# A change to a kernel

A Trainium2 kernel in raw Bass. Each change is traced through the code before it is run; then its result is given, and at the end why.

## The inputs

From the reference program:

~~~python
kernel_name = 'mk_vit_tower_d1_tok_img256_r4_b56edf'
~~~

The reference program's inputs, by name, type and shape:

~~~text
x: float32 [8, 64, 128, 64]
L0_tok_W: float32 [64, 1152]
L0_attn_w_qkv: float32 [64, 1536]
L0_attn_w_out: float32 [512, 64]
L0_attn_b_out: float32 [64]
L0_ffn_router_w1: float32 [64, 32]
L0_ffn_router_b1: float32 [32]
L0_ffn_router_w2: float32 [32, 6]
L0_ffn_router_b2: float32 [6]
L0_ffn_expert_w1: float32 [6, 64, 64]
L0_ffn_expert_b1: float32 [6, 64]
L0_ffn_expert_w2: float32 [6, 64, 64]
L0_ffn_expert_b2: float32 [6, 64]
L0_ffn_expert_w3: float32 [6, 64, 64]
L0_ffn_expert_b3: float32 [6, 64]
~~~

## The kernel

This version passes the check below. Parts that the changes do not touch are left out, as marked.

~~~python
from contextlib import ExitStack
import numpy as np
import concourse.bass as bass
from concourse import mybir
F32 = mybir.dt.float32
F32R = mybir.dt.float32r
ALU = mybir.AluOpType
ACT = mybir.ActivationFunctionType
AX = mybir.AxisListType
B, C, T, V = 8, 64, 128, 64
PATCH, STRIDE = 16, 8
NP = (T + STRIDE - PATCH) // STRIDE + 1
FREQ = PATCH // 2 + 1
D = 64
TOK = V * NP
P = 128
NT = TOK // P
CH = 512
NK = CH // P
H = 8
E = 6
PAIRS = E // 2
UNITS = PAIRS * 2
RH = 32
EPS = 1e-5
CG = 4
FOLD_K = CG * 2 * FREQ
WROWS = 32
FOLD_PARTS = (("fold", PATCH * CG), ("wfold", C // CG * D))
FIRST_PARTS = (("ident", P), ("wkv", 2 * H * D))
HEADS_PARTS = (("wqT", 4 * D), ("wo", 4 * D))
REST_PARTS = (("w1", E * D), ("w2", PAIRS * P), ("w3", PAIRS * D), ("rw1", P), ("b_out", D),
              ("b1", PAIRS), ("b2", PAIRS), ("rb1", 1), ("rw2", E), ("rb2", E),
              ("b3", D), ("sel", PAIRS * P), ("lower", E * E), ("halves", 2))
def width(parts):
    return sum(w for _, w in parts)
def columns(parts, name):
    start = 0
    for part, w in parts:
        if part == name:
            return slice(start, start + w)
        start += w
class Count:
    def __init__(self, register, scale, offset):
        self.register, self.scale, self.offset = register, scale, offset
    def __add__(self, n):
        return Count(self.register, self.scale, self.offset + n)
    def __sub__(self, n):
        return self + -n
    def __mul__(self, n):
        return Count(self.register, self.scale * n, self.offset * n)
    __rmul__ = __mul__
def value(n):
    return n.register * n.scale + n.offset if isinstance(n, Count) else n
def drain(i):
    return not isinstance(i, Count) and i >= B - 1
def last_step(i):
    return not isinstance(i, Count) and i == B
def constants():
# ... lines 60 to 76 left out
    return {
        "fold": as_f32(fold, FOLD_K, PATCH * CG),
        "ident": np.eye(P, dtype=np.float32),
        "sel": as_f32(sel, 2 * WROWS, PAIRS * P),
        "lower": as_f32(np.broadcast_to(lower, (P, E, E)), P, E * E),
        "halves": as_f32(halves, 2 * WROWS, 2),
    }
def build(nc, x, fold_in, first_in, heads_in, rest_in, out):
    with ExitStack() as ctx:
        def sb(name, shape, dt=F32):
            return ctx.enter_context(nc.sbuf_tensor(name, shape, dt))
        def sem(name):
            return ctx.enter_context(nc.semaphore(name))
        bank = [ctx.enter_context(nc.psum_tensor(f"bank{n}", [P, CH], F32)) for n in range(8)]
# ... lines 91 to 97 left out
        def z1_ps(u, last_batch):
            return bank[3] if last_batch and u % 3 == 2 else f_ps[u % 3]
        def z2_ps(u, i):
            return bank[0] if drain(i) and u % 2 else bank[5]
        def wb_ps(u, i):
            if last_step(i):
                return (bank[6], bank[1], bank[4], bank[2], bank[3], bank[6])[u]
            return bank[1] if drain(i) and u % 2 else bank[6]
        def outturn_ps(i):
            return bank[2] if drain(i) else bank[6]
        fold_all = sb("fold_all", [FOLD_K, width(FOLD_PARTS)])
        first_all = sb("first_all", [P, width(FIRST_PARTS)])
# ... lines 110 to 119 left out
        w1_sb = rest("w1")
        w2_sb = rest("w2").rearrange("p (q f) -> p q f", q=PAIRS)
        w3_sb = rest("w3").rearrange("p (q o) -> p q o", q=PAIRS)
        b1_sb, b2_sb = rest("b1"), rest("b2")
        b3_sb = rest_all[0:2 * WROWS, columns(REST_PARTS, "b3")]
# ... lines 125 to 130 left out
        halves_sb = rest_all[0:2 * WROWS, columns(REST_PARTS, "halves")]
        taps_sb = sb("taps_sb", [2 * PATCH * CG, CH])
        tap = sb("tap", [P, 2, 4, D])
        wkv_h = sb("wkv_h", [P, 2 * H, D], F32R)
        wkv_l = sb("wkv_l", [P, 2 * H, D], F32R)
        wmean = sb("wmean", [P, 2 * H])
        wkvT = sb("wkvT", [P, 2, 4, D])
        qkT = sb("qkT", [P, 4, 2, D])
        vo = sb("vo", [P, 2, 4, D])
        w1_h = sb("w1_h", [P, E * D], F32R)
        w1_l = sb("w1_l", [P, E * D], F32R)
        b3_h = sb("b3_h", [2 * WROWS, D], F32R)
        b3_l = sb("b3_l", [2 * WROWS, D])
        b3_hm = sb("b3_hm", [2 * WROWS, D])
        b3_st = sb("b3_st", [2 * WROWS, P], F32R)
        rw1_h = sb("rw1_h", [P, P], F32R)
        rw1_l = sb("rw1_l", [P, P], F32R)
        sel_r = sb("sel_r", [2 * WROWS, PAIRS * P], F32R)
        xt_first = sb("xt_first", [P, NP + 1, 4, V])
        xt = sb("xt", [P, NP + 1, 4, V])
        hT = sb("hT", [P, CH])
        h_tok = sb("h_tok", [P, NT, D])
        h_bias = sb("h_bias", [P, NT, D])
        xn = sb("xn", [P, NT, D])
        xn_split = sb("xn_split", [P, NT, 2 * D], F32R)
        xnT = sb("xnT", [P, 2 * CH], F32R)
        squares = [sb(f"squares{n}", [P, 2 * H, D]) for n in range(4)]
        sumsq = sb("sumsq", [P, NT, 2 * H])
        variance = sb("variance", [P, NT, 2 * H])
        varprod = sb("varprod", [P, NT, H])
        stdprod = sb("stdprod", [P, NT, H])
        rstd_kv = sb("rstd_kv", [P, NT, H])
        scaled = [sb(f"scaled{n}", [P, H, D]) for n in range(4)]
        moment = sb("moment", [P, CH])
        u_sb = sb("u_sb", [P, 4, D])
        g_h = sb("g_h", [P, D], F32R)
        g_l = sb("g_l", [P, D], F32R)
        h2 = sb("h2", [P, NT, D])
        h2_keep = sb("h2_keep", [P, NT, D])
        f_tok = sb("f_tok", [P, NT, D])
        f_split = sb("f_split", [P, NT, 2 * D], F32R)
        fT = sb("fT", [P, 2 * CH], F32R)
        rhid = sb("rhid", [RH, 2 * CH])
        rt = {n: sb("rt_" + n, [P, NT, E]) for n in ("logit", "shifted", "exp", "prob", "rank",
                                                     "chosen", "shifted2", "exp2", "kept", "weight")}
        rs = {n: sb("rs_" + n, [P, NT]) for n in ("max", "sum", "rsum", "pmax", "sum2", "rsum2")}
        above = sb("above", [P, NT, E, E])
        equal = sb("equal", [P, NT, E, E])
        before = sb("before", [P, NT, E, E])
        outrank = sb("outrank", [P, NT, E, E])
        wsplit = sb("wsplit", [P, NT, WROWS], F32R)
        wT = sb("wT", [2 * WROWS, CH], F32R)
        hid1 = [sb(f"hid1_{u}", [P, CH]) for u in range(UNITS)]
        hid2 = [sb(f"hid2_{u}", [P, CH]) for u in range(UNITS)]
        hidw = [sb(f"hidw_{n}", [P, CH]) for n in range(4)]
        outT = sb("outT", [P, CH])
        out_sb = sb("out_sb", [P, 2, NK, D])
        lnst = {s: {n: sb(f"ln{s}_{n}", [P, NT] + ([6] if n == "stats" else []))
                    for n in ("stats", "diff", "m2", "diff2", "var", "std", "rstd", "mean")}
                for s in "ab"}
        centred = sb("centred", [P, NT, D])
        zeros = sb("zeros", [P, P])
        taps_dram = nc.dram_tensor("taps_dram", [PATCH, C, D], F32, kind="Internal").ap()
        fold_loaded = sem("fold_loaded")
        first_loaded = sem("first_loaded")
        heads_loaded = sem("heads_loaded")
        rest_loaded = sem("rest_loaded")
        taps_mul = sem("taps_mul")
        taps_copied = sem("taps_copied")
        taps_stored = sem("taps_stored")
        taps_loaded = sem("taps_loaded")
        prep = sem("prep")
        prep_turned = sem("prep_turned")
        prep_act = sem("prep_act")
# ... lines 205 to 230 left out
        h2_ready = sem("h2_ready")
        h2_kept = sem("h2_kept")
        lnb = sem("lnb")
        lnb_std = sem("lnb_std")
        f_turned = sem("f_turned")
        fT_ready = sem("fT_ready")
        rh_done = sem("rh_done")
        rh_ready = sem("rh_ready")
        logits_done = sem("logits_done")
        route = sem("route")
        route_exp = sem("route_exp")
        w_turned = sem("w_turned")
        wT_ready = sem("wT_ready")
        z1_done = sem("z1_done")
        hid1_ready = sem("hid1_ready")
        z2_done = sem("z2_done")
        wb_done = sem("wb_done")
        hid2_ready = sem("hid2_ready")
        hidw_ready = sem("hidw_ready")
        z3_done = sem("z3_done")
        outT_ready = sem("outT_ready")
        out_turned = sem("out_turned")
        out_ready = sem("out_ready")
        out_stored = sem("out_stored")
        WARMING = 5
        LN_VAR = NT + 5
        LN_NORMED = NT + 9
        LN_STEPS = LN_NORMED + 2
        ROUTE_STEPS = 20
        def wait(eng, s, count):
            if isinstance(count, Count) or count > 0:
                eng.wait_ge(s, value(count))
        def steps(eng, step):
            step(-2, True, False, False, False)
            step(-1, True, True, False, False)
            step(0, True, True, True, False)
            step(1, True, True, True, True)
            with eng.Fori(0, B - 4) as n:
                step(Count(n, 1, 2), True, True, True, True)
            step(B - 2, False, True, True, True)
            step(B - 1, False, False, True, True)
            step(B, False, False, False, True)
        def patches_of(b):
            return xt_first if not isinstance(b, Count) and b == 0 else xt
        def group(tile):
            return (tile % NK) * 2 + tile // NK
        block = ctx.enter_context(nc.Block())
        @block.sync
        def _(sp):
            def load_x(b, halves=(0, 1)):
                xt = patches_of(b)
                loaded = first_x_loaded if xt is xt_first else x_loaded
                b = value(b)
                for j in halves:
                    src = x[b, :, :, :].rearrange("c (m q) v -> c m (q v)", q=STRIDE)
                    sp.dma_start(xt[64 * j:64 * j + 64, 0:NP].rearrange("c m s v -> c m (s v)"),
                                 src[:, :, 4 * j * V:(4 * j + 4) * V]).then_inc(loaded, 16)
                    sp.dma_start(xt[64 * j:64 * j + 64, NP],
                                 x[b, :, T - 1, :].unsqueeze(1).broadcast_to([C, 4, V])
                                 ).then_inc(loaded, 16)
            sp.dma_start(fold_all[:, :], fold_in).then_inc(fold_loaded, 16)
            load_x(0, (0,))
            sp.wait_ge(taps_copied, 1)
            rows = PATCH * CG
            for n in range(2):
                sp.dma_start(taps_dram.rearrange("t (g n c) o -> n (t g) (c o)", g=CG, n=2)[n],
                             taps_sb[n * rows:(n + 1) * rows, :]).then_inc(taps_stored, 16)
            load_x(0, (1,))
            sp.wait_ge(taps_stored, 32)
            for j in range(2):
                sp.dma_start(tap[64 * j:64 * j + 64].rearrange("c h s o -> c (h s) o"),
                             taps_dram[8 * j:8 * j + 8].rearrange("t c o -> c t o")
                             ).then_inc(taps_loaded, 16)
            sp.dma_start(first_all[:, :], first_in).then_inc(first_loaded, 16)
            sp.dma_start(heads_all[:, :], heads_in).then_inc(heads_loaded, 16)
            sp.dma_start(rest_all[:, :], rest_in).then_inc(rest_loaded, 16)
            load_x(1)
            def step(i, do_t, do_a, do_b, do_c, more=True):
                if do_t and do_a and more:
                    sp.wait_ge(tok_done, value(i + 3))
                    load_x(i + 3)
                if do_c:
                    sp.wait_ge(out_ready, value(i))
                    for a in range(2):
                        dst = out[value(i - 1)].rearrange("(v c a k) o -> a v c (k o)", c=2, a=2, k=NK)
                        sp.dma_start(dst[a], out_sb[64 * a:64 * a + 64].rearrange(
                            "v c k o -> v c (k o)")).then_inc(out_stored, 16)
            step(-2, True, False, False, False)
            step(-1, True, True, False, False)
            step(0, True, True, True, False)
            step(1, True, True, True, True)
            with sp.Fori(0, B - 5) as n:
                step(Count(n, 1, 2), True, True, True, True)
            step(B - 3, True, True, True, True, more=False)
            step(B - 2, False, True, True, True)
            step(B - 1, False, False, True, True)
            step(B, False, False, False, True)
            sp.wait_ge(out_stored, 2 * 16 * B)
        @block.tensor
        def _(pe):
# ... lines 331 to 339 left out
            def turn_heads():
                pe.wait_ge(prep, 3)
                for kv in range(2):
                    for q in range(4):
                        last = pe.transpose(f_ps[2][:, (kv * 4 + q) * D:(kv * 4 + q + 1) * D],
                                            wkv[0:D, kv * H + 2 * q:kv * H + 2 * q + 2, :],
                                            ident_sb[0:D, 0:D])
                last.then_inc(prep_turned, 1)
# ... lines 348 to 376 left out
            def scaled_products(b):
                pe.wait_ge(moment_copied, value(b + 1))
                pe.wait_ge(squared, value(2 * NT * b + 2 * NT))
                for h in range(H):
                    last = pe.matmul(u_ps[64 * (h % 2):64 * (h % 2) + 64, (h // 2) * D:(h // 2 + 1) * D],
                                     moment[:, h * D:(h + 1) * D], vo[:, h % 2, h // 2, :],
                                     start=True, stop=True)
                last.then_inc(u_done, 1)
            def gate_matrix(b):
                pe.wait_ge(u_copied, value(b + 1))
                for q in range(4):
                    last = pe.matmul(g_ps[:, 0:D], qkT[:, q].rearrange("p c i -> p (c i)"),
                                     u_sb[:, q, :], start=(q == 0), stop=(q == 3))
                last.then_inc(g_done, 1)
            def attention(b):
                pe.wait_ge(g_split, value(2 * b + 2))
                for n in range(NT):
                    for g in (g_h, g_l):
                        last = pe.matmul(y_ps[:, group(n) * D:(group(n) + 1) * D],
                                         xnT[:, n * P:(n + 1) * P], g[:, :],
                                         start=(g is g_h), stop=(g is g_l))
                last.then_inc(y_done, 1)
            def step(i, do_t, do_a, do_b, do_c):
                t, a, b, c = i + 2, i + 1, i, i - 1
                def turn_h():
                    pe.wait_ge(hT_ready, value(a + 1))
                    wait(pe, squared, 2 * NT * a)
                    for k in range(NK):
                        last = pe.transpose(hturn_ps[:, k * P:(k + 1) * P], hT[:, k * P:(k + 1) * P],
                                            ident_sb[:, :])
                    last.then_inc(h_turned, 1)
                def turn_weights():
                    if not isinstance(c, Count) and c in (0, B - 1):
                        pe.wait_ge(route, ROUTE_STEPS * (c + 1))
                    for k in range(NK):
                        last = pe.transpose(wturn_ps[0:2 * WROWS, k * P:(k + 1) * P],
                                            wsplit[:, 2 * k:2 * k + 2, :].bitcast(F32), ident_sb[:, :])
                    last.then_inc(w_turned, 1)
                def first(u, c=c):
                    pair, ch = u // 2, u % 2
                    last_batch = drain(i) and c == b
                    if last_batch and u == 0:
                        pe.wait_ge(hid2_ready, UNITS * c - 1)
                    elif last_batch and u == 1:
                        pe.wait_ge(hidw_ready, UNITS * c - 1)
                    elif last_batch and u == 2:
                        pe.wait_ge(rh_ready, 2 * B)
                    elif u == 0:
                        wait(pe, hid2_ready, UNITS * c)
                    elif u == 1:
                        wait(pe, out_ready, c)
                    elif u == 2:
                        wait(pe, outT_ready, c)
                    else:
                        pe.wait_ge(hid1_ready, value(UNITS * c + u - 2))
                    for w in (w1_h, w1_l):
                        last = pe.matmul(z1_ps(u, last_batch)[:, :], w[:, pair * P:(pair + 1) * P],
                                         fT[:, ch * CH:(ch + 1) * CH],
                                         start=(w is w1_h), stop=(w is w1_l))
                    last.then_inc(z1_done, 1)
                def second(u, c=c):
                    if u < 2:
                        pe.wait_ge(hid1_ready, value(UNITS * c + 4))
                    if drain(i):
                        pe.wait_ge(hid2_ready, UNITS * c + max(u - 1, 0))
                    elif u > 0:
                        pe.wait_ge(hid2_ready, value(UNITS * c + u))
                    pe.matmul(z2_ps(u, i)[:, :], w2_sb[:, u // 2, :], hid1[u][:, :],
                              start=True, stop=True).then_inc(z2_done, 1)
                def spread(u):
                    pair, ch = u // 2, u % 2
                    if u == 0:
                        pe.wait_ge(hid1_ready, value(UNITS * c + 5))
                        pe.wait_ge(wT_ready, value(c + 1))
                    elif not last_step(i):
                        pe.wait_ge(hidw_ready, value(UNITS * c + (u - 1 if drain(i) else u)))
                    elif u == 3:
                        pe.wait_ge(out_ready, c)
                    elif u == 5:
                        pe.wait_ge(hidw_ready, UNITS * c + 1)
                    r = slice(WROWS * ch, WROWS * ch + 2 * E)
                    pe.matmul(wb_ps(u, i)[:, :], sel_r[r, pair * P:(pair + 1) * P], wT[r, :],
                              start=True, stop=True).then_inc(wb_done, 1)
                def third(pair):
                    if pair == 0:
                        pe.matmul(z3_ps[:, :], b3_st[:, :], wT[:, :], start=True, stop=False)
                    pe.wait_ge(hidw_ready, value(UNITS * c + 2 * pair + 2))
                    for ch in range(2):
                        pe.matmul(z3_ps[64 * ch:64 * ch + 64, :], w3_sb[:, pair, :],
                                  hidw[(2 * pair + ch) % 4][:, :], start=False,
                                  stop=(pair == PAIRS - 1)).then_inc(z3_done, 1)
                def turn_out():
                    pe.wait_ge(outT_ready, value(c + 1))
                    if drain(i):
                        pe.wait_ge(h2_ready, B)
                    for k in range(NK):
                        last = pe.transpose(outturn_ps(i)[:, k * P:(k + 1) * P], outT[:, k * P:(k + 1) * P],
                                            ident_sb[:, :])
                    last.then_inc(out_turned, 1)
                def turn_f():
                    pe.wait_ge(lnb, value(LN_STEPS * b + LN_STEPS))
                    if do_c:
                        pe.wait_ge(wT_ready, value(c + 1))
                    else:
                        pe.wait_ge(hT_ready, b + 3)
                    for ch in range(2):
                        for k in range(NK):
                            last = pe.transpose(fturn_ps[ch][:, k * P:(k + 1) * P],
                                                f_split[:, group(ch * NK + k), :].bitcast(F32),
                                                ident_sb[:, :])
                        last.then_inc(f_turned, 1)
                def router_hidden():
                    pe.wait_ge(fT_ready, value(2 * b + 2))
                    for ch in range(2):
                        for w in (rw1_h, rw1_l):
                            last = pe.matmul(rh_ps[ch][:, :], w[:, :], fT[:, ch * CH:(ch + 1) * CH],
                                             start=(w is rw1_h), stop=(w is rw1_l))
                        last.then_inc(rh_done, 1)
                def logits():
                    pe.wait_ge(rh_ready, value(2 * b + 2))
                    for n in range(NT):
                        last = pe.matmul(logit_ps[:, group(n) * 8:group(n) * 8 + E],
                                         rhid[:, n * P:(n + 1) * P], rw2_sb[:, :], start=True, stop=True)
                    last.then_inc(logits_done, 1)
                def turn_xn():
                    pe.wait_ge(lna, value(LN_STEPS * a + LN_STEPS))
                    if do_b:
                        pe.wait_ge(u_copied, value(b + 1))
                    for ch in range(2):
                        for k in range(NK):
                            last = pe.transpose(xturn_ps[ch][:, k * P:(k + 1) * P],
                                                xn_split[:, group(ch * NK + k), :].bitcast(F32),
                                                ident_sb[:, :])
                        last.then_inc(xn_turned, 1)
# ... lines 511 to 525 left out
                def moments(n, a=a):
                    if n == 0:
                        if do_b:
                            pe.wait_ge(route, value(ROUTE_STEPS * b + 1))
                    pe.wait_ge(scaled_ready, value(NT * a + n + 2))
                    for tile in (n, n + 1):
                        r = 64 * (tile % 2)
                        pe.matmul(moment_ps[r:r + 64, :], xn[:, group(tile), :], scaled[tile % 4][:, :, :],
                                  start=(n == 0), stop=(n == NT - 2)).then_inc(moment_done, 1)
# ... lines 535 to 556 left out
                if not do_b:
# ... lines 558 to 560 left out
                    tokens(t, 1)
                    pe.wait_ge(prep, PREP_STEPS)
                if do_b and not do_c:
                    moments(NT - 2, b)
# ... lines 565 to 684 left out
        def _(act):
            act.wait_ge(taps_mul, 1)
            nc.scalar.activation(taps_sb[:, :], f_ps[0][:, :], ACT.Copy).then_inc(taps_copied, 1)
            def copy_turned_heads():
                act.wait_ge(prep_turned, 1)
                nc.scalar.activation(wkvT[:, :, :, :], f_ps[2][:, :].rearrange(
                    "p (a q j) -> p a q j", a=2, q=4), ACT.Copy).then_inc(prep_act, 1)
            def copy_heads():
                act.wait_ge(prep_mul, 2)
                nc.scalar.activation(qkT[:, :, :, :], bank[4][:, 0:4 * D].rearrange(
                    "p (q i) -> p q i", q=4).unsqueeze(2).broadcast_to([P, 4, 2, D]), ACT.Copy,
                    scale=1.0 / TOK).then_inc(prep_act, 1)
                for n in range(2):
                    nc.scalar.activation(vo[:, n], bank[5 + n][:, 0:4 * D].rearrange(
                        "p (q o) -> p q o", q=4), ACT.Copy).then_inc(prep_act, 1)
            def step(i, do_t, do_a, do_b, do_c):
                t, a, b, c = i + 2, i + 1, i, i - 1
                def square(n):
                    for half in range(2):
                        m = 2 * n + half
                        act.wait_ge(kv_done, value(2 * NT * a + m + 1))
                        if half == 0:
                            wait(act, reduced, NT * a + n - 3)
                        nc.scalar.activation(squares[n % 4][:, half * H:(half + 1) * H, :],
                                             bank[m % 3][:, :].rearrange("p (h d) -> p h d", d=D),
                                             ACT.Square).then_inc(squared, 1)
                def std(n):
                    act.wait_ge(varred, value(NT * a + n + 2))
                    nc.scalar.activation(stdprod[:, n:n + 2, :], varprod[:, n:n + 2, :],
                                         ACT.Sqrt).then_inc(std_ready, 1)
                def relu1(u, c=c):
                    act.wait_ge(z1_done, value(UNITS * c + u + 1))
                    wait(act, z2_done, UNITS * (c - 1) + u + 1)
                    nc.scalar.activation(hid1[u][:, :], z1_ps(u, drain(i) and c == b)[:, :], ACT.Relu,
                                         bias=b1_sb[:, u // 2:u // 2 + 1]).then_inc(hid1_ready, 1)
                def relu2(u, c=c):
                    act.wait_ge(z2_done, value(UNITS * c + u + 1))
                    wait(act, hidw_ready, UNITS * (c - 1) + u + 1)
                    nc.scalar.activation(hid2[u][:, :], z2_ps(u, i)[:, :], ACT.Relu,
                                         bias=b2_sb[:, u // 2:u // 2 + 1]).then_inc(hid2_ready, 1)
                def keep_h2():
                    wait(act, out_ready, c)
                    nc.scalar.activation(h2_keep[:, :, :], h2[:, :, :], ACT.Copy).then_inc(h2_kept, 1)
                def router_exp(count, dst, src):
                    act.wait_ge(route, value(ROUTE_STEPS * b + count))
                    nc.scalar.activation(rt[dst][:, :, :], rt[src][:, :, :], ACT.Exp).then_inc(route_exp, 1)
                def copy_f():
                    for ch in range(2):
                        act.wait_ge(f_turned, value(2 * b + ch + 1))
                        nc.scalar.activation(fT[:, ch * CH:(ch + 1) * CH], fturn_ps[ch][:, :],
                                             ACT.Copy).then_inc(fT_ready, 1)
                def router_relu():
                    for ch in range(2):
                        act.wait_ge(rh_done, value(2 * b + ch + 1))
                        wait(act, logits_done, b)
                        nc.scalar.activation(rhid[:, ch * CH:(ch + 1) * CH], rh_ps[ch][0:RH, :], ACT.Relu,
                                             bias=rb1_sb[:, 0:1]).then_inc(rh_ready, 1)
                def copy_out():
                    act.wait_ge(z3_done, value(UNITS * c + UNITS))
                    wait(act, out_turned, c)
                    nc.scalar.activation(outT[:, :], z3_ps[:, :], ACT.Copy).then_inc(outT_ready, 1)
                def copy_tokens():
                    act.wait_ge(tok_done, value(t + 1))
                    wait(act, h_turned, t)
                    nc.scalar.activation(hT[:, :].rearrange("p (k a v) -> p a k v", k=NK, a=2),
                                         tok_ps[:, :].rearrange("p (a k v) -> p a k v", k=NK, a=2),
                                         ACT.Copy).then_inc(hT_ready, 1)
                def norm_std(chain, count, st, ready):
                    act.wait_ge(chain, value(count + LN_VAR))
                    nc.scalar.activation(st["std"][:, :], st["var"][:, :], ACT.Sqrt).then_inc(ready, 1)
                if do_a:
                    act.wait_ge(h_turned, value(a + 1))
                    wait(act, bias_added, a)
                    wait(act, lna, LN_STEPS * a)
                    nc.scalar.activation(h_tok[:, :, :], hturn_ps[:, :].rearrange("p (g o) -> p g o", o=D),
                                         ACT.Copy).then_inc(h_ready, 1)
                if do_a and not do_b:
                    copy_turned_heads()
                if do_b and not do_c:
                    norm_std(lna, LN_STEPS * a, lnst["a"], lna_std)
                if do_c:
                    act.wait_ge(w_turned, value(c + 1))
                    wait(act, z3_done, UNITS * c)
                    nc.scalar.activation(wT[:, :], wturn_ps[0:2 * WROWS, :], ACT.Copy).then_inc(wT_ready, 1)
                if do_c and do_b:
                    relu1(0)
                    relu1(1)
                if do_b:
                    act.wait_ge(moment_done, value(NT * b + NT))
                    wait(act, u_done, b)
                    nc.scalar.activation(moment[:, :], moment_ps[:, :], ACT.Copy).then_inc(moment_copied, 1)
                if do_b:
                    act.wait_ge(u_done, value(b + 1))
                    wait(act, g_done, b)
                    nc.scalar.activation(u_sb[:, :, :], u_ps[:, 0:4 * D].rearrange(
                        "p (q o) -> p q o", q=4), ACT.Copy).then_inc(u_copied, 1)
                if do_a and (do_c or not do_b):
                    norm_std(lna, LN_STEPS * a, lnst["a"], lna_std)
                if do_a and not do_b:
                    copy_heads()
                if do_c and not do_b:
                    for u in range(2, UNITS):
                        relu2(u)
                if do_c:
# ... lines 789 to 818 left out
                for ch in range(2):
                    act.wait_ge(xn_turned, value(2 * a + ch + 1))
                    nc.scalar.activation(xnT[:, ch * CH:(ch + 1) * CH], xturn_ps[ch][:, :],
                                         ACT.Copy).then_inc(xnT_ready, 1)
                if do_b and not do_c:
                    square(0)
                    norm_std(lnb, LN_STEPS * b, lnst["b"], lnb_std)
# ... lines 826 to 841 left out
                    return
                if not do_b:
                    for n in range(NT):
                        square(n)
# ... lines 846 to 879 left out
                if do_c:
                    relu2(5)
                square(6)
                std(4)
                if do_t:
                    copy_tokens()
                square(7)
                if do_c:
                    copy_out()
                std(6)
            steps(act, step)
        @block.gpsimd
        def _(pool):
            pool.wait_ge(rest_loaded, 16)
            def step(i, do_t, do_a, do_b, do_c):
                a = i + 1
                if do_a:
                    pool.wait_ge(h_ready, value(a + 1))
                    wait(pool, h2_ready, a)
                    nc.gpsimd.tensor_tensor(h_bias[:, :, :], h_tok[:, :, :],
                                            bout_bc[:, :].unsqueeze(1).broadcast_to([P, NT, D]),
                                            ALU.add).then_inc(bias_added, 1)
                    for n in range(NT):
                        pool.wait_ge(rstd_ready, value((NT * a + 2 * (n // 2) + 2)))
                        wait(pool, moment_done, NT * a + n - 3)
                        nc.gpsimd.tensor_tensor(
                            scaled[n % 4][:, :, :],
                            xn[:, group(n), :].unsqueeze(1).broadcast_to([P, H, D]),
                            rstd_kv[:, n, :].unsqueeze(2).broadcast_to([P, H, D]),
                            ALU.mult).then_inc(scaled_ready, 1)
            steps(pool, step)
        @block.vector
        def _(dve):
            vec = nc.vector
            bcast_d = lambda t: t.unsqueeze(2).broadcast_to([P, NT, D])
            bcast_e = lambda t: t.unsqueeze(2).broadcast_to([P, NT, E])
            vec.memset(zeros[:, :], 0.0).then_inc(prep, 1)
            dve.wait_ge(first_loaded, 16)
            vec.tensor_reduce(wmean[:, :], wkv[:, :, :], AX.X, ALU.add, negate=True).then_inc(prep, 1)
            dve.wait_ge(prep, 2)
            vec.scalar_tensor_tensor(wkv[:, :, :], wmean[:, :].unsqueeze(2).broadcast_to([P, 2 * H, D]),
                                     1.0 / D, wkv[:, :, :], ALU.mult, ALU.add).then_inc(prep, 1)
            dve.wait_ge(prep, 3)
            vec.tensor_copy(wkv_h[:, :, :], wkv[:, :, :]).then_inc(prep, 1)
            dve.wait_ge(prep, 4)
            vec.tensor_tensor(wkv_l[:, :, :], wkv[:, :, :], wkv_h[:, :, :].bitcast(F32),
                              ALU.subtract).then_inc(prep, 1)
            vec.tensor_copy(wsplit[:, :, :], zeros[:, 0:WROWS].unsqueeze(1).broadcast_to(
                [P, NT, WROWS])).then_inc(prep, 1)
            vec.tensor_copy(b3_st[:, :], zeros[0:2 * WROWS, :]).then_inc(prep, 1)
            dve.wait_ge(rest_loaded, 16)
            vec.tensor_copy(w1_h[:, :], w1_sb[:, :]).then_inc(prep, 1)
            vec.tensor_copy(rw1_h[:, :], rw1_sb[:, :]).then_inc(prep, 1)
            vec.tensor_copy(b3_h[:, :], b3_sb[:, :]).then_inc(prep, 1)
            vec.tensor_copy(sel_r[:, :], sel_sb[:, :]).then_inc(prep, 1)
            dve.wait_ge(prep, 11)
            vec.tensor_tensor(w1_l[:, :], w1_sb[:, :], w1_h[:, :].bitcast(F32), ALU.subtract).then_inc(prep, 1)
            vec.tensor_tensor(rw1_l[:, :], rw1_sb[:, :], rw1_h[:, :].bitcast(F32),
                              ALU.subtract).then_inc(prep, 1)
            vec.tensor_tensor(b3_l[:, :], b3_sb[:, :], b3_h[:, :].bitcast(F32), ALU.subtract).then_inc(prep, 1)
            vec.tensor_scalar(b3_hm[:, :], b3_h[:, :].bitcast(F32), halves_sb[:, 0:1], None,
                              ALU.mult).then_inc(prep, 1)
            dve.wait_ge(prep, 15)
            for q in range(2):
                r = slice(WROWS * q, WROWS * (q + 1))
                vec.scalar_tensor_tensor(b3_st[r, D * q:D * (q + 1)], b3_l[r, :], halves_sb[r, 1:2],
                                         b3_hm[r, :], ALU.mult, ALU.add).then_inc(prep, 1)
            dve.wait_ge(prep, PREP_STEPS)
            def norm_stats(src, st, chain, base):
                for g in range(NT):
                    vec.bn_stats(st["stats"][:, g, :], src[:, g, :]).then_inc(chain, 1)
                dve.wait_ge(chain, value(base + NT))
                s = st["stats"]
                vec.tensor_tensor(st["diff"][:, :], s[:, :, 1], s[:, :, 4], ALU.subtract).then_inc(chain, 1)
                vec.tensor_tensor(st["m2"][:, :], s[:, :, 2], s[:, :, 5], ALU.add).then_inc(chain, 1)
                dve.wait_ge(chain, value(base + NT + 2))
                vec.scalar_tensor_tensor(st["diff2"][:, :], st["diff"][:, :], D / 4.0, st["diff"][:, :],
                                         ALU.mult, ALU.mult).then_inc(chain, 1)
# ... lines 958 to 965 left out
                vec.tensor_tensor(centred[:, :, :], src[:, :, :], bcast_d(st["mean"][:, :]),
                                  ALU.subtract).then_inc(chain, 1)
            def norm(dst, split, st, chain, base, std_sem, std_count):
                dve.wait_ge(std_sem, value(std_count))
                vec.reciprocal(st["rstd"][:, :], st["std"][:, :]).then_inc(chain, 1)
                dve.wait_ge(chain, value(base + NT + 8))
                vec.tensor_tensor(dst[:, :, :], centred[:, :, :], bcast_d(st["rstd"][:, :]),
                                  ALU.mult).then_inc(chain, 1)
                dve.wait_ge(chain, value(base + LN_NORMED))
                vec.tensor_copy(split[:, :, 0:D], dst[:, :, :]).then_inc(chain, 1)
                dve.wait_ge(chain, value(base + LN_NORMED + 1))
                vec.tensor_tensor(split[:, :, D:2 * D], dst[:, :, :], split[:, :, 0:D].bitcast(F32),
                                  ALU.subtract).then_inc(chain, 1)
            def routing(b, part):
                base = ROUTE_STEPS * b
                done = [(0, 3, 14)[part]]
                def then(ins):
                    ins.then_inc(route, 1)
                    done[0] += 1
                def settle():
                    dve.wait_ge(route, value(base + done[0]))
                if part == 0:
# ... lines 988 to 994 left out
                    then(vec.tensor_tensor(rt["shifted"][:, :, :], rt["logit"][:, :, :], bcast_e(rs["max"][:, :]),
                                           ALU.subtract))
                elif part == 1:
                    dve.wait_ge(route_exp, value(2 * b + 1))
# ... lines 999 to 1019 left out
                    then(vec.tensor_tensor(rt["shifted2"][:, :, :], rt["prob"][:, :, :], bcast_e(rs["pmax"][:, :]),
                                           ALU.subtract))
                else:
                    dve.wait_ge(route_exp, value(2 * b + 2))
                    wait(dve, w_turned, b)
                    then(vec.tensor_tensor(rt["kept"][:, :, :], rt["exp2"][:, :, :], rt["chosen"][:, :, :],
                                           ALU.mult))
# ... lines 1027 to 1038 left out
                    then(vec.tensor_tensor(parts[:, :, :, 1, :], twice, parts[:, :, :, 0, :].bitcast(F32),
                                           ALU.subtract))
                    assert done[0] == ROUTE_STEPS
            def step(i, do_t, do_a, do_b, do_c):
                a, b, c = i + 1, i, i - 1
                def reduce(n):
                    dve.wait_ge(squared, value(2 * NT * a + 2 * n + 2))
                    vec.tensor_reduce(sumsq[:, n, :], squares[n % 4][:, :, :], AX.X,
                                      ALU.add).then_inc(reduced, 1)
                def vars_of(n):
                    dve.wait_ge(reduced, value(NT * a + n + 2))
                    vec.tensor_scalar(variance[:, n:n + 2, :], sumsq[:, n:n + 2, :], 1.0 / D, EPS,
                                      ALU.mult, ALU.add).then_inc(varred, 1)
                    dve.wait_ge(varred, value(NT * a + n + 1))
                    vec.tensor_tensor(varprod[:, n:n + 2, :], variance[:, n:n + 2, 0:H],
                                      variance[:, n:n + 2, H:2 * H], ALU.mult).then_inc(varred, 1)
                def rstd(n):
                    dve.wait_ge(std_ready, value((NT // 2) * a + n // 2 + 1))
                    vec.reciprocal(rstd_kv[:, n:n + 2, :], stdprod[:, n:n + 2, :]).then_inc(rstd_ready, 2)
                def weigh(u):
                    dve.wait_ge(hid2_ready, value(UNITS * c + u + 1))
                    dve.wait_ge(wb_done, value(UNITS * c + u + 1))
                    wait(dve, z3_done, UNITS * c + u - 3)
                    vec.tensor_tensor(hidw[u % 4][:, :], hid2[u][:, :], wb_ps(u, i)[:, :],
                                      ALU.mult).then_inc(hidw_ready, 1)
                def output():
                    dve.wait_ge(out_turned, value(c + 1))
                    dve.wait_ge(h2_kept, value(c + 1))
                    wait(dve, out_stored, 32 * c)
                    vec.tensor_tensor(out_sb[:, :, :, :].rearrange("p c k o -> p k c o"),
                                      outturn_ps(i)[:, :].rearrange("p (k c o) -> p k c o", k=NK, c=2),
                                      h2_keep[:, :, :].rearrange("p (k c) o -> p k c o", c=2),
                                      ALU.add).then_inc(out_ready, 1)
                if do_a:
                    dve.wait_ge(h_ready, value(a + 1))
                    norm_stats(h_tok, lnst["a"], lna, LN_STEPS * a)
                def split_g():
                    dve.wait_ge(g_done, value(b + 1))
                    wait(dve, y_done, b)
                    vec.tensor_copy(g_h[:, :], g_ps[:, 0:D]).then_inc(g_split, 1)
                    dve.wait_ge(g_split, value(2 * b + 1))
                    vec.tensor_tensor(g_l[:, :], g_ps[:, 0:D], g_h[:, :].bitcast(F32),
                                      ALU.subtract).then_inc(g_split, 1)
                def norm_a():
                    wait(dve, moment_done, NT * a)
                    wait(dve, scaled_ready, NT * a)
                    norm(xn, xn_split, lnst["a"], lna, LN_STEPS * a, lna_std, a + 1)
                def add_attention():
                    dve.wait_ge(y_done, value(b + 1))
                    dve.wait_ge(bias_added, value(b + 1))
                    wait(dve, h2_kept, b)
                    vec.tensor_tensor(h2[:, :, :], y_ps[:, :].rearrange("p (g o) -> p g o", o=D),
                                      h_bias[:, :, :], ALU.add).then_inc(h2_ready, 1)
                    dve.wait_ge(h2_ready, value(b + 1))
                    norm_stats(h2, lnst["b"], lnb, LN_STEPS * b)
                def norm_b():
                    wait(dve, f_turned, 2 * b)
                    norm(f_tok, f_split, lnst["b"], lnb, LN_STEPS * b, lnb_std, b + 1)
                if do_b and not do_c:
                    norm_a()
                    split_g()
# ... lines 1100 to 1106 left out
                    reduce(3)
                    vars_of(2)
                    reduce(4)
                    rstd(2)
                    reduce(5)
                    vars_of(4)
                    routing(b, 0)
                    rstd(4)
                    routing(b, 1)
                    reduce(6)
                    reduce(7)
                    vars_of(6)
                    routing(b, 2)
                    rstd(6)
                    return
                if do_b:
                    split_g()
                if do_a:
                    norm_a()
                if do_b:
                    add_attention()
                if do_c:
                    weigh(0)
                if do_b:
                    norm_b()
                if do_c:
                    weigh(1)
                if not do_a:
                    if do_c:
                        weigh(2)
                        weigh(3)
                    if do_b:
                        routing(b, 0)
                    if do_c:
                        weigh(4)
                    if do_b:
                        routing(b, 1)
                    if do_c:
                        weigh(5)
                    if do_b:
                        routing(b, 2)
                    if do_c:
                        output()
                    return
                if not do_b:
                    for n in range(NT):
                        reduce(n)
# ... lines 1154 to 1177 left out
                    weigh(4)
                reduce(5)
                vars_of(4)
                if do_b:
                    routing(b, 2)
                if do_c:
                    weigh(5)
                reduce(6)
                rstd(4)
                reduce(7)
                vars_of(6)
                rstd(6)
                if do_c:
                    output()
            steps(dve, step)
PREP_STEPS = 17
def kernel(**inputs):
    import concourse.bacc as bacc
    from concourse.bass_utils import run_bass_kernel_spmd
    g = {k: np.asarray(v) for k, v in inputs.items()}
    w_tok, w_qkv = g["L0_tok_W"], g["L0_attn_w_qkv"]
    w1, w2, w3 = (g[f"L0_ffn_expert_w{n}"] for n in (1, 2, 3))
    rows = lambda a: np.broadcast_to(a.reshape(1, -1), (P, a.size))
    w2_diagonal = np.zeros((2, D, PAIRS, 2, D), np.float32)
    rw1_padded = np.zeros((P, P), np.float32)
    b3_rows = np.zeros((2, WROWS, D), np.float32)
    for q in range(2):
        w2_diagonal[q, :, :, q] = w2.reshape(PAIRS, 2, D, D)[:, q].transpose(1, 0, 2)
        rw1_padded[q * D:(q + 1) * D, 0:RH] = g["L0_ffn_router_w1"]
        for r in range(4):
            b3_rows[q, r * E:(r + 1) * E] = g["L0_ffn_expert_b3"]
    wkv = w_qkv[:, H * D:]
    w1_cols = w1.transpose(1, 0, 2).reshape(D, E * D)
    parts = {
        "wfold": w_tok.reshape(D, 2, FREQ, CG, C // CG).transpose(3, 1, 2, 4, 0).reshape(FOLD_K, -1),
        "wkv": np.concatenate([wkv, wkv]),
        "wqT": w_qkv[:, :H * D].T.reshape(4, P, D).transpose(1, 0, 2).reshape(P, -1),
        "wo": g["L0_attn_w_out"].reshape(4, P, D).transpose(1, 0, 2).reshape(P, -1),
        "w1": np.concatenate([w1_cols, w1_cols]),
        "w2": w2_diagonal.reshape(P, -1),
        "w3": w3.reshape(PAIRS, P, D).transpose(1, 0, 2).reshape(P, -1),
        "rw1": rw1_padded,
        "b_out": rows(g["L0_attn_b_out"]),
        "b1": g["L0_ffn_expert_b1"].reshape(PAIRS, P).T,
        "b2": g["L0_ffn_expert_b2"].reshape(PAIRS, P).T,
        "rb1": g["L0_ffn_router_b1"].reshape(RH, 1),
        "rw2": g["L0_ffn_router_w2"],
        "rb2": rows(g["L0_ffn_router_b2"]),
        "b3": b3_rows.reshape(-1, D),
        **constants(),
    }
    def packed(names, height):
        array = np.zeros((height, width(names)), np.float32)
        for name, _ in names:
            array[:len(parts[name]), columns(names, name)] = parts[name]
        return array
    laid = {"x": g["x"], "fold": packed(FOLD_PARTS, FOLD_K), "first": packed(FIRST_PARTS, P),
            "heads": packed(HEADS_PARTS, P), "rest": packed(REST_PARTS, P)}
    nc = bacc.Bacc("TRN2", target_bir_lowering=False, num_devices=1)
    arrays, args = {}, []
    for name, array in laid.items():
        array = np.ascontiguousarray(array)
        arrays[f"in_{name}"] = array
        args.append(nc.dram_tensor(f"in_{name}", array.shape, F32, kind="ExternalInput").ap())
    out = nc.dram_tensor("out", (B, TOK, D), F32, kind="ExternalOutput").ap()
    build(nc, *args, out)
    r = run_bass_kernel_spmd(nc, [arrays], core_ids=[0])
    return r.results[0]["out"]
~~~

## The check

Each version is built for the chip and then run in the instruction-level simulator with its race detector on. The run must end, and the outputs must be finite and agree with the reference within bounds. A version can fail by a data race, a semaphore race, a deadlock, NaN or inf, wrong values, a read of memory that it has not written, or a refusal by the build. The simulator fills memory that was never written with NaN and refuses most reads of bytes that still belong to an earlier tile.

## Change 1, to the kernel above

~~~diff
--- before.py
+++ after.py
@@ -143,6 +143,8 @@
         b3_l = sb("b3_l", [2 * WROWS, D])
         b3_hm = sb("b3_hm", [2 * WROWS, D])
         b3_st = sb("b3_st", [2 * WROWS, P], F32R)
+        w2_h = sb("w2_h", [P, PAIRS, P], F32R)
+        w2_l = sb("w2_l", [P, PAIRS, P], F32R)
         rw1_h = sb("rw1_h", [P, P], F32R)
         rw1_l = sb("rw1_l", [P, P], F32R)
         sel_r = sb("sel_r", [2 * WROWS, PAIRS * P], F32R)
@@ -181,6 +183,8 @@
         wsplit = sb("wsplit", [P, NT, WROWS], F32R)
         wT = sb("wT", [2 * WROWS, CH], F32R)
         hid1 = [sb(f"hid1_{u}", [P, CH]) for u in range(UNITS)]
+        hid1_h = [sb(f"hid1_h{u}", [P, CH], F32R) for u in range(3)]
+        hid1_l = [sb(f"hid1_l{u}", [P, CH], F32R) for u in range(3)]
         hid2 = [sb(f"hid2_{u}", [P, CH]) for u in range(UNITS)]
         hidw = [sb(f"hidw_{n}", [P, CH]) for n in range(4)]
         outT = sb("outT", [P, CH])
@@ -243,6 +247,8 @@
         wT_ready = sem("wT_ready")
         z1_done = sem("z1_done")
         hid1_ready = sem("hid1_ready")
+        high_ready = sem("high_ready")
+        low_ready = sem("low_ready")
         z2_done = sem("z2_done")
         wb_done = sem("wb_done")
         hid2_ready = sem("hid2_ready")
@@ -441,8 +447,15 @@
                         pe.wait_ge(hid2_ready, UNITS * c + max(u - 1, 0))
                     elif u > 0:
                         pe.wait_ge(hid2_ready, value(UNITS * c + u))
-                    pe.matmul(z2_ps(u, i)[:, :], w2_sb[:, u // 2, :], hid1[u][:, :],
-                              start=True, stop=True).then_inc(z2_done, 1)
+                    if drain(i):
+                        products = [(w2_sb, hid1[u])]
+                    else:
+                        pe.wait_ge(low_ready, value(UNITS * c + u + 1))
+                        products = [(w2_h, hid1_h[u % 3]), (w2_h, hid1_l[u % 3]), (w2_l, hid1_h[u % 3])]
+                    for n, (w, h) in enumerate(products):
+                        last = pe.matmul(z2_ps(u, i)[:, :], w[:, u // 2, :], h[:, :],
+                                         start=(n == 0), stop=(n == len(products) - 1))
+                    last.then_inc(z2_done, 1)
                 def spread(u):
                     pair, ch = u // 2, u % 2
                     if u == 0:
@@ -714,7 +727,8 @@
                                          ACT.Sqrt).then_inc(std_ready, 1)
                 def relu1(u, c=c):
                     act.wait_ge(z1_done, value(UNITS * c + u + 1))
-                    wait(act, z2_done, UNITS * (c - 1) + u + 1)
+                    wait(act, z2_done if not isinstance(c, Count) and c == B - 1 else low_ready,
+                         UNITS * (c - 1) + u + 1)
                     nc.scalar.activation(hid1[u][:, :], z1_ps(u, drain(i) and c == b)[:, :], ACT.Relu,
                                          bias=b1_sb[:, u // 2:u // 2 + 1]).then_inc(hid1_ready, 1)
                 def relu2(u, c=c):
@@ -892,13 +906,24 @@
         def _(pool):
             pool.wait_ge(rest_loaded, 16)
             def step(i, do_t, do_a, do_b, do_c):
-                a = i + 1
+                a, c = i + 1, i - 1
+                def low(u):
+                    pool.wait_ge(high_ready, value(UNITS * c + u + 1))
+                    nc.gpsimd.tensor_tensor(hid1_l[u % 3][:, :], hid1[u][:, :], hid1_h[u % 3][:, :].bitcast(F32),
+                                            ALU.subtract).then_inc(low_ready, 1)
+                if do_c and do_a:
+                    low(0)
+                    low(1)
                 if do_a:
                     pool.wait_ge(h_ready, value(a + 1))
                     wait(pool, h2_ready, a)
                     nc.gpsimd.tensor_tensor(h_bias[:, :, :], h_tok[:, :, :],
                                             bout_bc[:, :].unsqueeze(1).broadcast_to([P, NT, D]),
                                             ALU.add).then_inc(bias_added, 1)
+                if do_c and do_a:
+                    for u in range(2, UNITS):
+                        low(u)
+                if do_a:
                     for n in range(NT):
                         pool.wait_ge(rstd_ready, value((NT * a + 2 * (n // 2) + 2)))
                         wait(pool, moment_done, NT * a + n - 3)
@@ -929,17 +954,20 @@
             vec.tensor_copy(b3_st[:, :], zeros[0:2 * WROWS, :]).then_inc(prep, 1)
             dve.wait_ge(rest_loaded, 16)
             vec.tensor_copy(w1_h[:, :], w1_sb[:, :]).then_inc(prep, 1)
+            vec.tensor_copy(w2_h[:, :, :], w2_sb).then_inc(prep, 1)
             vec.tensor_copy(rw1_h[:, :], rw1_sb[:, :]).then_inc(prep, 1)
             vec.tensor_copy(b3_h[:, :], b3_sb[:, :]).then_inc(prep, 1)
             vec.tensor_copy(sel_r[:, :], sel_sb[:, :]).then_inc(prep, 1)
-            dve.wait_ge(prep, 11)
+            dve.wait_ge(prep, 12)
+            vec.tensor_tensor(w2_l[:, :, :], w2_sb, w2_h[:, :, :].bitcast(F32),
+                              ALU.subtract).then_inc(prep, 1)
             vec.tensor_tensor(w1_l[:, :], w1_sb[:, :], w1_h[:, :].bitcast(F32), ALU.subtract).then_inc(prep, 1)
             vec.tensor_tensor(rw1_l[:, :], rw1_sb[:, :], rw1_h[:, :].bitcast(F32),
                               ALU.subtract).then_inc(prep, 1)
             vec.tensor_tensor(b3_l[:, :], b3_sb[:, :], b3_h[:, :].bitcast(F32), ALU.subtract).then_inc(prep, 1)
             vec.tensor_scalar(b3_hm[:, :], b3_h[:, :].bitcast(F32), halves_sb[:, 0:1], None,
                               ALU.mult).then_inc(prep, 1)
-            dve.wait_ge(prep, 15)
+            dve.wait_ge(prep, 17)
             for q in range(2):
                 r = slice(WROWS * q, WROWS * (q + 1))
                 vec.scalar_tensor_tensor(b3_st[r, D * q:D * (q + 1)], b3_l[r, :], halves_sb[r, 1:2],
@@ -1061,6 +1089,10 @@
                     wait(dve, z3_done, UNITS * c + u - 3)
                     vec.tensor_tensor(hidw[u % 4][:, :], hid2[u][:, :], wb_ps(u, i)[:, :],
                                       ALU.mult).then_inc(hidw_ready, 1)
+                def high(u):
+                    dve.wait_ge(hid1_ready, value(UNITS * c + u + 1))
+                    wait(dve, z2_done, UNITS * c + u - 2)
+                    vec.tensor_copy(hid1_h[u % 3][:, :], hid1[u][:, :]).then_inc(high_ready, 1)
                 def output():
                     dve.wait_ge(out_turned, value(c + 1))
                     dve.wait_ge(h2_kept, value(c + 1))
@@ -1119,18 +1151,26 @@
                     routing(b, 2)
                     rstd(6)
                     return
+                if do_c and do_a:
+                    high(0)
+                    high(1)
                 if do_b:
                     split_g()
                 if do_a:
                     norm_a()
                 if do_b:
                     add_attention()
+                if do_c and do_a:
+                    high(2)
                 if do_c:
                     weigh(0)
                 if do_b:
                     norm_b()
                 if do_c:
                     weigh(1)
+                if do_c and do_a:
+                    for u in range(3, UNITS):
+                        high(u)
                 if not do_a:
                     if do_c:
                         weigh(2)
@@ -1190,7 +1230,7 @@
                 if do_c:
                     output()
             steps(dve, step)
-PREP_STEPS = 17
+PREP_STEPS = 19
 def kernel(**inputs):
     import concourse.bacc as bacc
     from concourse.bass_utils import run_bass_kernel_spmd
~~~

### Trace

1. Hunks in order.
 - SBUF adds `w2_h`, `w2_l` [P, 3, 128] F32R.
 - SBUF adds `hid1_h`, `hid1_l`, three [P, 512] F32R each, slot u % 3.
 - Semaphores `high_ready`, `low_ready` are added.
 - `second(u)`: outside the drain it waits `low_ready` and issues three matmuls into bank 5; in the drain it issues the old matmul.
 - `relu1` waits `low_ready` in place of `z2_done`, except for c == B-1.
 - Pool gets `low(u)`: two before `h_bias`, four after.
 - Vector preparation gets two instructions; its waits become 12 and 17.
 - Vector gets `high(u)`: 0 and 1 after `norm_stats`, 2 after `add_attention`, 3 to 5 after `weigh(1)`.
 - `PREP_STEPS` becomes 19.

2. Space, bytes per partition.
 - Packed inputs: 4352 + 4608 + 2048 + 6628 = 17636 (assuming `heads_all` and `rest_all` have the packed widths).
 - `taps_sb` through `vo`: 18496, giving 36132. `w1_h` through `sel_r`: 6912, giving 43044.
 - Two patch buffers of 17 * 4 * 64 * 4 = 17408: 77860. `hT` through `xnT`: 16384, giving 94244.
 - `squares` 16384, statistics 1792, `scaled` 8192: 120612. `moment`, `u_sb`, `g_h`, `g_l`: 124196.
 - `h2` through `fT`: 14336, giving 138532. `rhid`, `rt`, `rs`, the four rank tensors: 149348.
 - `wsplit`, `wT`: 152420. `hid1`, `hid2`, `hidw`: 185188. `outT`, `out_sb`, `lnst`, `centred`, `zeros`: 192676.
 - The growth is 2 * 1536 + 6 * 2048 = 15360, so the sum is 208036. The Trainium skill, on its SBUF page, gives about 208 KiB usable, 212992 bytes. The remainder is 4956 bytes; rounding of small tensors costs far less. Any buffer in the left-out lines would have to exceed that. It fits on the printed lines.

3. Preparation counts. Increments: `zeros` 1, `wmean` 2, `wkv` 3, `wkv_h` 4, `wkv_l` 5, `wsplit` 6, `b3_st` 7, `w1_h` 8, `w2_h` 9, `rw1_h` 10, `b3_h` 11, `sel_r` 12. `dve.wait_ge(prep, 12)` therefore covers `w2_h` before `w2_l` reads it. Then `w2_l` 13, `w1_l` 14, `rw1_l` 15, `b3_l` 16, `b3_hm` 17, and the wait for 17 precedes the `b3_st` pair, which ends at 19 = `PREP_STEPS`. The added steps come after count 8, so `pe.wait_ge(prep, 3)` keeps its meaning. PE waits `PREP_STEPS` in step -1, long before any `second`.

4. Are the operands legal? `w2_h[:, u // 2, :]` is [P, 128] F32R and `hid1_h[...]` is [P, 512] F32R, so both operands of each product share the dtype, and 512 fp32 fill one bank. The drain pairs F32 with F32. The Pool operands `hid1`, `hid1_h`, `hid1_l` are all SBUF, which matters since GpSimd has no PSUM access. Pool writing an F32R output is new among the printed lines; the Trainium skill does not forbid it, and the dtype is declared on the destination as it is on the Vector-written splits. A small doubt stays.

5. Accumulation. The first product has start=True, the last stop=True, and `last.then_inc(z2_done, 1)` sits on the third. Per the Trainium skill's TensorE page, matmuls complete in program order, so one increment covers all three. `relu2` waits for it before reading bank 5, and the next `second` waits `hid2_ready` 6c+u first. For u = 0, is the previous batch's last `relu2` finished? `first(0)` waits `hid2_ready` 6c, and `second(0)` needs the z1 products through `hid1_ready` 6c+4. Closed.

6. Is slot u % 3 overwritten early? `high(3)` at c = 0 waits `z2_done` 1, the completion of `second(0)`, the last reader of `hid1_h[0]`. `low(0)`, the other reader, precedes `second(0)` through `low_ready` 1. At c = 1, `high(0)` waits 6 - 2 = 4, so `second(3)` is done; `high(1)` 5; `high(2)` 6. For c = 0, counts -2, -1, 0 skip the wait, with no earlier reader. `low(u)` writes `hid1_l[u % 3]` only after `high_ready` 6c+u+1, hence after that same `z2_done`. In the Fori the Count values give the same arithmetic.

7. Is `hid1[u]` overwritten while read? `relu1(u)` at batch c waits `low_ready` 6(c-1)+u+1; that completed `low(u)` has read `hid1[u]`, and `high(u)` finished before it. With B = 8, steps 1 to 6 (c = 0 to 5) run `high` and `low`; `low_ready` ends at 36. Step 7 has c = 6: `relu1(5)` waits 36, met. Its `second` takes the drain branch and reads `hid1` directly. Batch 7 (c == B-1) waits `z2_done` 36+u+1, guarding those direct reads. `drain(i)` is true for i >= 7, precisely where `do_a` is false, so the PE, Pool and Vector conditions agree.

8. Does the early pair on Vector deadlock? `high(0)`, `high(1)` precede `split_g`. ACT runs `relu1(0)`, `relu1(1)` before the `moment` copy, and `g_done` follows that copy; so `split_g` already depended on both. `first(1)` needs `out_ready` c, given in the preceding Vector step. Their `low_ready` is from the preceding step too. No cycle.

9. Does `high(2)` block? It wants `hid1_ready` 6c+3, while the next `weigh(0)` already needed `second(0)`, which waits 6c+4. Attention does not wait for it. On Pool, `low(2)` is behind `h_bias`, which needs `h2_ready` b+1; `add_attention` gives that just before `high(2)`. Pool's `low(0)` sits behind the preceding step's `scaled` tile 7, which needs only `moment_done` for tiles 0 to 3 and its own `rstd`.

10. `high(3)` and `high(4)` want `z2_done` 6c+1 and 6c+2, both implied by `weigh(0)` and `weigh(1)`. `high(5)` wants `hid1_ready` 6c+6 and `z2_done` 6c+3, thus `second(2)`. That needs `low(2)` (available) and `hid2_ready` 6c+2 (implied by `weigh(1)`). Could PE or ACT first require a `reduce` of this step, now queued behind `high(5)`? `square(4)` needs `reduced` 8a+1, and `moments(0)` needs `rstd`. Where `second(2)` and `relu1(5)` stand among these is in left-out step lines. The printed ACT tail has `relu2(5)` before `square(6)`, with `relu2` interleaved among the squares, which is compatible with `second(2)` coming before tile 4. Left open.

11. Semaphore races. Each new semaphore is incremented by one engine only: `high_ready` by Vector, `low_ready` by Pool. Every wait counts a prefix of that engine's instructions.

12. Weighing. The riskiest new access is `high(u)` rewriting `hid1_h[u % 3]`, closed by `wait(dve, z2_done, UNITS * c + u - 2)`. Split products lose only the low-by-low term, so values should hold. What could still fail is a wait cycle at `high(5)` through the left-out order, then the narrow space margin. The forecast is a pass.

Verdict before the run: it passes the check (chance of passing: 77 in 100).

### Result

The version passed the check.

## Why change 1 passed

A near version was refused by the build:

~~~text
AssertionError: ran out of SBUF while allocating tensor centred (dt.float32[128, 8, 64]); need 2048B, have 1184B (base=228160, top=229344)
  line 1284, in kernel: build(nc, *args, out)
  line 195, in build: centred = sb("centred", [P, NT, D])
  line 87, in sb: return ctx.enter_context(nc.sbuf_tensor(name, shape, dt))
~~~

From that version to this one:

~~~diff
--- before.py
+++ after.py
@@ -184,5 +184,5 @@
         wT = sb("wT", [2 * WROWS, CH], F32R)
         hid1 = [sb(f"hid1_{u}", [P, CH]) for u in range(UNITS)]
-        hid1_h = [sb(f"hid1_h{u}", [P, CH], F32R) for u in range(UNITS)]
+        hid1_h = [sb(f"hid1_h{u}", [P, CH], F32R) for u in range(3)]
         hid1_l = [sb(f"hid1_l{u}", [P, CH], F32R) for u in range(3)]
         hid2 = [sb(f"hid2_{u}", [P, CH]) for u in range(UNITS)]
@@ -452,5 +452,5 @@
                     else:
                         pe.wait_ge(low_ready, value(UNITS * c + u + 1))
-                        products = [(w2_h, hid1_h[u]), (w2_h, hid1_l[u % 3]), (w2_l, hid1_h[u])]
+                        products = [(w2_h, hid1_h[u % 3]), (w2_h, hid1_l[u % 3]), (w2_l, hid1_h[u % 3])]
                     for n, (w, h) in enumerate(products):
                         last = pe.matmul(z2_ps(u, i)[:, :], w[:, u // 2, :], h[:, :],
@@ -910,6 +910,5 @@
                 def low(u):
                     pool.wait_ge(high_ready, value(UNITS * c + u + 1))
-                    wait(pool, z2_done, UNITS * c + u - 2)
-                    nc.gpsimd.tensor_tensor(hid1_l[u % 3][:, :], hid1[u][:, :], hid1_h[u][:, :].bitcast(F32),
+                    nc.gpsimd.tensor_tensor(hid1_l[u % 3][:, :], hid1[u][:, :], hid1_h[u % 3][:, :].bitcast(F32),
                                             ALU.subtract).then_inc(low_ready, 1)
                 if do_c and do_a:
@@ -1093,6 +1092,6 @@
                 def high(u):
                     dve.wait_ge(hid1_ready, value(UNITS * c + u + 1))
-                    wait(dve, z2_done, UNITS * (c - 1) + u + 1)
-                    vec.tensor_copy(hid1_h[u][:, :], hid1[u][:, :]).then_inc(high_ready, 1)
+                    wait(dve, z2_done, UNITS * c + u - 2)
+                    vec.tensor_copy(hid1_h[u % 3][:, :], hid1[u][:, :]).then_inc(high_ready, 1)
                 def output():
                     dve.wait_ge(out_turned, value(c + 1))
~~~

The narrowest place is SBUF space. The near version declared `hid1_h` with `range(UNITS)`, six buffers of 2048 bytes per partition. Its build stopped at `centred`: "need 2048B, have 1184B (base=228160, top=229344)". This version has `range(3)`, which frees 3 * 2048 = 6144 bytes. By that arithmetic `centred` starts at 222016 and `zeros` ends at 224576, 4768 below the top. The limit is the builder's and comes from the message. The SBUF page's 224 KiB (229376 bytes), less 16 KiB of scratch, agrees with it to within 32 bytes if the base includes the scratch; the message does not say so.

With three slots, `high(3)` rewrites what `second(0)` reads. `wait(dve, z2_done, UNITS * c + u - 2)` orders this: at c = 0, u = 3 it waits for 1, and at c = 1, u = 0 for 4, the end of `second(3)`. `second(u)` waits for `low_ready` at `UNITS * c + u + 1`, so Pool's read of that slot is finished as well. The same wait, through `high_ready`, protects `hid1_l[u % 3]`. Three slots without that wait: not run.

`hid1` is protected by `relu1`'s wait for `low_ready`, or for `z2_done` when c is B-1. The completed run also shows that the added waits do not deadlock.

The trace in hindsight. The forecast was right. Step 2 (space) and step 6 (slot reuse) decided it. Step 2's 208036 bytes recounts correctly. Its remainder of 4956 is an estimate; the message implies 4768, and the 188 bytes between them are not itemised by it.

Step 7 is false in "precisely where `do_a` is false": `step(-2, True, False, False, False)` also has `do_a` false while `drain(-2)` is false. The conditions agree only where `do_c` holds, and that is enough here.

Step 2 assumed the packed widths. Step 10 rested on left-out step lines and stayed open; the pass settles its wait cycle for the simulator. It also shows that the checker accepts Pool's F32R write from step 4, and settles nothing about a chip. No second fault was named.

To carry over. When a change splits an operand into extra SBUF buffers, add up the bytes per partition against the usable limit. Where a ring is shortened to fit, check that the write to slot u % 3 waits for every reader of instance u - 3, across the batch boundary too.
